# A change to a kernel

A Trainium2 kernel in Tile for eight cores. Each change is traced through the code before it is run; then its result is given, and at the end why.

## The inputs

From the reference program:

~~~python
kernel_name = 'mk_prb_d2_jaxref_r8_f5b2c4'
~~~

The reference program's inputs, by name, type and shape, before any split over the cores:

~~~text
L0_attn_x: bfloat16 [16, 256, 128]
L0_attn_Wq: bfloat16 [128, 128]
L0_attn_Wk: bfloat16 [128, 128]
L0_attn_Wv: bfloat16 [128, 128]
L0_attn_Wo: bfloat16 [128, 128]
L0_ffn_Wg: bfloat16 [128, 8]
L0_ffn_bg: bfloat16 [8]
L0_ffn_W1: bfloat16 [8, 128, 512]
L0_ffn_b1: bfloat16 [8, 512]
L0_ffn_W2: bfloat16 [8, 512, 128]
L0_ffn_b2: bfloat16 [8, 128]
L1_attn_w_qkv: bfloat16 [128, 384]
L1_attn_w_proj: bfloat16 [128, 128]
L1_attn_b_proj: bfloat16 [128]
L1_ffn_W_r: bfloat16 [128, 128]
L1_ffn_W_k: bfloat16 [128, 128]
L1_ffn_W_v: bfloat16 [128, 128]
L1_ffn_mu_r: bfloat16 [128]
L1_ffn_mu_k: bfloat16 [128]
~~~

## The kernel

This version passes the check below. Lines that stand in the diff are not repeated here, as marked.

~~~python
import ml_dtypes
import numpy as np
from concourse import mybir
BF = mybir.dt.bfloat16
F32 = mybir.dt.float32
ACTF = mybir.ActivationFunctionType
ALU = mybir.AluOpType
ET = mybir.EngineType
NT = 4
P = 128
E = 8
HB = 4
NH = 16
DH = 8
def input_shard_spec():
    return {"L0_attn_x": (("core_a", "core_b", "hbm"), None, None)}
def _constants():
    p = np.arange(P)
    ident = np.eye(P, dtype=np.float32)
    swap = (p // 8) * 8 + (p % 8 + 4) % 8
    perm = np.zeros((P, P), np.float32)
    perm[swap, p] = 1.0
    cmask = ((p % 64)[:, None] <= np.arange(64)[None, :]).astype(np.float32)
    bdm = ((p // DH)[:, None, None] == np.arange(NH)[None, :, None]) * np.ones((1, 1, 9))
    bdm = bdm.reshape(P, 144).astype(np.float32)
    hm = (((p // 8) % 4)[:, None] == np.arange(4)[None, :]).astype(np.float32)
    half = DH // 2
    inv = (np.float32(10000.0) ** (-np.arange(half, dtype=np.float32) / np.float32(half))).astype(np.float32)
    ang = (np.arange(256, dtype=np.float32)[:, None] * inv[None, :]).astype(np.float32)
    c = np.cos(ang).T
    s = np.sin(ang).T
    d = p % 8
    cos = c[d % 4]
    sin = s[d % 4] * np.where(d < 4, -1.0, 1.0)[:, None]
    blob = np.concatenate([ident, perm, hm, cmask, bdm, cos, sin], axis=1)
    return blob.astype(ml_dtypes.bfloat16)
def kernel(tc, ins, outs):
    nc = tc.nc
    out = outs[0]
    V, A, G, T, S = nc.vector, nc.scalar, nc.gpsimd, nc.tensor, nc.sync
    blob_np = _constants()
    blob_d = nc.inline_tensor(blob_np, name="cst_blob")
    NB = blob_np.shape[1]
    from contextlib import ExitStack
    with ExitStack() as ctx:
# ... lines 46 to 66 stand in the diff
                in_=ins["L0_attn_x"].rearrange("b (p m) f -> p b (m f)", m=2))
    blob = cst.tile([P, NB], BF, name="blob")
    A.dma_start(out=blob[:], in_=blob_d[:, :])
    A.preload_act_table_set("natural_log_exp_and_others")
    names7 = ["L0_attn_Wk", "L0_attn_Wq", "L0_attn_Wv", "L0_attn_Wo", "L1_ffn_W_r", "L1_ffn_W_k", "L1_ffn_W_v"]
    wraw = cst.tile([P, 7, P], BF, name="wraw")
    for i in range(3):
        S.dma_start(out=wraw[:, i, :], in_=ins[names7[i]][:, :])
    wg = cst.tile([P, E], BF, name="wg")
    S.dma_start(out=wg[:], in_=ins["L0_ffn_Wg"][:, :])
    b1r = cst.tile([E, 512], BF, name="b1r")
    S.dma_start(out=b1r[:], in_=ins["L0_ffn_b1"][:, :])
    w1 = cst.tile([P, E, 512], BF, name="w1")
    w2 = cst.tile([P, E, HB, P], BF, name="w2")
    S.dma_start(out=w1[:, 0, :], in_=ins["L0_ffn_W1"][0])
    S.dma_start(out=wraw[:, 3, :], in_=ins[names7[3]][:, :])
    bg = cst.tile([P, E], BF, name="bg")
    S.dma_start(out=bg[:], in_=ins["L0_ffn_bg"][:].unsqueeze(0).broadcast_to([P, E]))
    S.dma_start(out=w2[:, 0], in_=ins["L0_ffn_W2"][0].rearrange("(p b) f -> p b f", b=HB))
    b2 = cst.tile([P, P], BF, name="b2")
    for e in range(1, E):
        S.dma_start(out=w1[:, e, :], in_=ins["L0_ffn_W1"][e])
        S.dma_start(out=w2[:, e], in_=ins["L0_ffn_W2"][e].rearrange("(p b) f -> p b f", b=HB))
    G.memset(b2[:], 0.0)
    S.dma_start(out=b2[0:E, :], in_=ins["L0_ffn_b2"][:, :])
    for i in range(4, 7):
        S.dma_start(out=wraw[:, i, :], in_=ins[names7[i]][:, :])
    mu = cst.tile([P, 2], BF, name="mu")
    S.dma_start(out=mu[:, 0:1], in_=ins["L1_ffn_mu_r"][:].unsqueeze(1))
    S.dma_start(out=mu[:, 1:2], in_=ins["L1_ffn_mu_k"][:].unsqueeze(1))
    wqkv = cst.tile([P, 3 * P], BF, name="wqkv")
    S.dma_start(out=wqkv[:], in_=ins["L1_attn_w_qkv"][:, :])
    wproj = cst.tile([P, P], BF, name="wproj")
    S.dma_start(out=wproj[:], in_=ins["L1_attn_w_proj"][:, :])
    bproj = cst.tile([P, P], BF, name="bproj")
    G.memset(bproj[:], 0.0)
    S.dma_start(out=bproj[0:1, :], in_=ins["L1_attn_b_proj"][:].unsqueeze(0))
    o = 0
    ident = blob[:, o:o + P]; o += P
    perm = blob[:, o:o + P]; o += P
    hmb = blob[:, o:o + 4]; o += 4
    cmask = blob[:, o:o + 64]; o += 64
    bdm = blob[:, o:o + 144]; o += 144
    cosT = blob[:, o:o + 256]; o += 256
    sinT = blob[:, o:o + 256]; o += 256
    dmy = cst.tile([P, 512], BF, name="dmy")
    V.memset(dmy[:], 0.0)
    eps_t = cst.tile([P, 1], F32, name="eps_t")
    V.memset(eps_t[:], 1e-5)
    neg1 = cst.tile([P, 1], F32, name="neg1")
    V.memset(neg1[:], -1.0)
    vm = cst.tile([P, NT, NH, 2, 9], BF, name="vm")
    G.memset(vm[:], 0.0)
    for c in range(2):
        G.memset(vm[64 * c:64 * c + 64, :, :, c, 8:9], 1.0)
    ones_row = cst.tile([P, P], BF, name="ones_row")
    G.memset(ones_row[:], 0.0)
    G.memset(ones_row[0:1, :], 1.0)
    ones_all = cst.tile([P, 512], BF, name="ones_all")
# ... lines 126 to 133 stand in the diff
    G.tensor_copy(hm[:], hmb)
    def warm(n, cols=512):
# ... lines 136 to 183 stand in the diff
    def w1_mm(i):
        e, hb = divmod(i, HB)
        h_ps = ph.tile([P, 512], F32, name="h_ps", tag="h")
        T.matmul(h_ps[:], w1[:, e].rearrange("f (p b) -> f b p", b=HB)[:, hb, :], xnT_f, start=True, stop=True)
# ... lines 188 to 230 stand in the diff
        return ap.unsqueeze(2).broadcast_to([P, NT, E])
    G.tensor_tensor(tmpg[:], lgr[:, 4, :].unsqueeze(1).broadcast_to([P, NT, E]), bt(mv0[:, :, 0]), ALU.mult)
# ... lines 233 to 263 stand in the diff
        V.tensor_scalar(qm[:, jj, :], qT[:], hm[:, jj:jj + 1], None, ALU.mult)
    msk = wk.tile([P, NT, E], F32, name="msk")
    V.tensor_tensor(msk[:], lg[:], bt(top[:, :, 1]), ALU.is_ge)
    em = wk.tile([P, NT, E], F32, name="em")
    V.tensor_tensor(em[:], eg[:], msk[:], ALU.mult)
    sums = wk.tile([P, 2, NT], F32, name="sums")
    V.tensor_reduce(sums[:, 0, :], eg[:], mybir.AxisListType.X, ALU.add)
    V.tensor_reduce(sums[:, 1, :], em[:], mybir.AxisListType.X, ALU.add)
    den = wk.tile([P, NT], F32, name="den")
    V.scalar_tensor_tensor(den[:], sums[:, 0, :], 1e-8, sums[:, 1, :], ALU.mult, ALU.add)
    V.reciprocal(den[:], den[:])
    sel = wk.tile([P, NT, E], F32, name="sel")
    V.tensor_tensor(sel[:], em[:], bt(den[:, :]), ALU.mult)
    selb = wk.tile([P, NT, E], BF, name="selb")
    V.tensor_copy(selb[:], sel[:])
    kvm = []
    for b in range(2):
        st_ps = pm.tile([P, 3, 144], F32, name="st_ps", tag="m")
        parts = [(2 * b, 0), (2 * b, 1), (2 * b + 1, 0)]
        for ci in range(3):
            for n in range(ci + 1):
                t, c = parts[n]
                T.matmul(st_ps[:, ci, :], ktok[:, t, :], vm[:, t, :, c, :], start=(n == 0), stop=(n == ci))
# ... lines 287 to 295 stand in the diff
    yy = {}
    def u_score(b, g):
        def f():
            s_ps = pm.tile([P, 2, 4, 64], F32, name="s_ps", tag="m")
            rows = slice(32 * g, 32 * g + 32)
            for j in range(2):
                for c in range(2):
                    tok = (2 * b + j) * P + 64 * c
                    T.matmul(s_ps[64 * c:64 * c + 64, j], kT[rows, tok:tok + 64], qm[rows, :, tok:tok + 64],
                             start=True, stop=True)
            V.tensor_tensor(sT[b][:, g].rearrange("p j q t -> p (j q) t"),
# ... lines 307 to 322 stand in the diff
                    continue
                tok = t * P + 64 * c
                T.matmul(at_ps[rows, c, :], qT[:, tok:tok + 64], kvm[b][:, ci - 1, :],
                         start=False, stop=(c == 1))
            if j == 1:
                av = at_ps.rearrange("p c (h n) -> p (c h) n", n=9)
                rec = wk.tile([P, 32], F32, name=f"rec{b}")
                V.tensor_scalar(rec[:], av[:, :, 8], 1e-6, None, ALU.max)
                V.reciprocal(rec[:], rec[:])
                y = wk.tile([P, 32, 8], BF, name=f"y{b}")
                V.tensor_tensor(y[:], av[:, :, 0:8], rec.unsqueeze(2).broadcast_to([P, 32, 8]), ALU.mult)
                yy[b] = y
        return f
    def u_yT(b):
        def f():
            yT_ps = pm.tile([P, 2, 2, 64], BF, name="yT_ps", tag="m")
            for c in range(2):
                T.transpose(yT_ps[:, c].rearrange("p j t -> p (j t)"),
                            yy[b][:, 16 * c:16 * c + 16, :].rearrange("p h e -> p (h e)"), ident)
            V.tensor_copy(yT[:, b].rearrange("p (j c t) -> p c j t", c=2, j=2), yT_ps[:])
        return f
    def u_wo(b):
        def f():
            for m in range(2):
# ... lines 347 to 355 stand in the diff
            T.transpose(selT_ps[:, t, :], selb[:, t, :], ident)
        V.tensor_copy(selT[0:E], selT_ps[:])
    def u_b2():
        for t in range(NT):
            T.matmul(X2[:, t, :], selT[:, t, :], b2[:], start=False, stop=False)
    def u_wo_T():
        wo_ps = pm.tile([P, P], BF, name="wo_ps", tag="m")
        T.transpose(wo_ps[:], wraw[:, 3, :], ident)
        V.tensor_copy(wT[:, WO, :], wo_ps[:])
    wf = cst.tile([P, 5, P], BF, name="wf")
    def u_w4():
        w4_ps = pm.tile([P, 3, P], BF, name="w4_ps", tag="m")
        for i in range(3):
            T.transpose(w4_ps[:, i, :], wraw[:, 4 + i, :], ident)
        w4 = wk.tile([P, 3, P], BF, name="w4")
        V.tensor_copy(w4[:], w4_ps[:])
        mu1 = cst.tile([P, 2], F32, name="mu1")
        G.tensor_scalar(mu1[:], mu[:], -1.0, 1.0, ALU.mult, ALU.add)
        muf = cst.tile([P, 2], F32, name="muf")
        G.tensor_copy(muf[:], mu[:])
        for i in range(2):
            G.tensor_scalar(wf[:, 2 * i, :], w4[:, i, :], muf[:, i:i + 1], 1.0, ALU.mult, ALU.mult)
            G.tensor_scalar(wf[:, 2 * i + 1, :], w4[:, i, :], mu1[:, i:i + 1], 1.0, ALU.mult, ALU.mult)
# ... lines 379 to 390 stand in the diff
        if hb == 0:
# ... lines 392 to 519 stand in the diff
~~~

## The check

Each version is built for the chip and then run in the instruction-level simulator with its race detector on. The run must end, and the outputs must be finite and agree with the reference within bounds. A version can fail by a data race, a semaphore race, a deadlock, NaN or inf, wrong values, a read of memory that it has not written, or a refusal by the build. The simulator fills memory that was never written with NaN and refuses most reads of bytes that still belong to an earlier tile. Tile gives a tile its slot at its first write; tiles of one tag take their slots in the order in which the code first writes them, while other ready work may be reordered; a deadlock over slots is found when the kernel is built.

## Change 1, to the kernel above

~~~diff
--- before.py
+++ after.py
@@ -46,21 +46,22 @@
         cst = ctx.enter_context(tc.sbuf_pool(name="cst", bufs=1))
         wk = ctx.enter_context(tc.sbuf_pool(name="wk", bufs=1))
         mo = ctx.enter_context(tc.sbuf_pool(name="mo", bufs=3))
-        ph = ctx.enter_context(tc.psum_pool(name="ph", bufs=2))
+        ph = ctx.enter_context(tc.psum_pool(name="ph", bufs=3))
         po = ctx.enter_context(tc.psum_pool(name="po", bufs=2))
         px = ctx.enter_context(tc.psum_pool(name="px", bufs=1))
-        pm = ctx.enter_context(tc.psum_pool(name="pm", bufs=3))
+        pm = ctx.enter_context(tc.psum_pool(name="pm", bufs=2))
         with tc.manual_schedule():
-            fin = body(tc, nc, ins, cst, wk, mo, ph, po, px, pm, blob_d, NB, V, A, G, T, S)
-        every = wk.tile([P, 8, NT * P], BF, name="every")
-        finf = fin.rearrange("p t f -> p (t f)")
-        with tc.collective(replica_groups=[list(range(8))], shared_outs=[every[:]], sems=1) as cc:
-            (recv,) = cc.sems
-            cc.remote_dma_broadcast_einops(every[:], finf, remote_sem=recv, repeat="R p f -> S p R f")
-            cc.wait_inc(recv, 16, acquire=[every[:]])
-        for r in range(8):
-            S.dma_start(out=out[2 * r:2 * r + 2].rearrange("b (p m) f -> p b (m f)", m=2),
-                        in_=every[:, r, :].rearrange("p (b f) -> p b f", b=2))
+            fins = body(tc, nc, ins, cst, wk, mo, ph, po, px, pm, blob_d, NB, V, A, G, T, S)
+        every = [wk.tile([P, 8, 2 * P], BF, name=f"every{b}") for b in range(2)]
+        with tc.collective(replica_groups=[list(range(8))], shared_outs=[every[0][:], every[1][:]], sems=2) as cc:
+            for b in range(2):
+                cc.remote_dma_broadcast_einops(every[b][:], fins[b].rearrange("p m f -> p (m f)"),
+                                               remote_sem=cc.sems[b], repeat="R p f -> S p R f")
+            for b in range(2):
+                cc.wait_inc(cc.sems[b], 16, acquire=[every[b][:]])
+        ov = out.rearrange("(r b) (p m) f -> b p r (m f)", b=2, m=2)
+        for b in range(2):
+            (S if b == 0 else A).dma_start(out=ov[b], in_=every[b][:])
 def body(tc, nc, ins, cst, wk, mo, ph, po, px, pm, blob_d, NB, V, A, G, T, S):
     x_sb = cst.tile([P, NT, P], BF, name="x_sb")
     S.dma_start(out=x_sb.rearrange("p (b m) f -> p b (m f)", m=2),
@@ -126,8 +127,8 @@
     G.memset(ones_all[:], 1.0)
     selT = wk.tile([P, NT, P], BF, name="selT")
     G.memset(selT[:], 0.0)
-    v1 = wk.tile([P, NT, 2, P], BF, name="v1")
-    G.memset(v1[:, :, 1, :], 1.0)
+    v1 = wk.tile([P, NT, NH, 9], BF, name="v1")
+    G.memset(v1[:, :, :, 8:9], 1.0)
     xs = wk.tile([P, 2, 257], BF, name="xs")
     G.memset(xs[:, :, 0:1], 0.0)
     hm = cst.tile([P, 4], F32, name="hm")
@@ -136,48 +137,50 @@
         for _ in range(n):
             d_ps = ph.tile([P, 512], F32, name="d_ps", tag="h")
             T.matmul(d_ps[:, 0:cols], dmy[:, 0:P], dmy[:, 0:cols], start=True, stop=True)
-    warm(9)
+    warm(5)
     def ln_half(src, st, mv, b):
         for t in (2 * b, 2 * b + 1):
             V.bn_stats(out=st[:, t, :], in_=src(t))
         for t in (2 * b, 2 * b + 1):
             V.bn_aggr(out=mv[:, t, :], in_=st[:, t, :])
-    def rstd_half(mv, rs, b):
-        r = rs[:, 2 * b:2 * b + 2]
-        A.activation(r, mv[:, 2 * b:2 * b + 2, 1], ACTF.Ln, bias=eps_t[:])
-        A.activation(r, r, ACTF.Exp, scale=-0.5)
     st0 = wk.tile([P, NT, 6], F32, name="st0")
     mv0 = wk.tile([P, NT, 2], F32, name="mv0")
     rs0 = wk.tile([P, NT], F32, name="rs0")
-    nb0 = wk.tile([P, 2], F32, name="nb0")
     xn = wk.tile([P, NT, P], BF, name="xn")
     for b in range(2):
         ln_half(lambda t: x_sb[:, t, :], st0, mv0, b)
-        rstd_half(mv0, rs0, b)
-    for t in (0, 1):
+        r = rs0[:, 2 * b:2 * b + 2]
+        A.activation(r, mv0[:, 2 * b:2 * b + 2, 1], ACTF.Ln, bias=eps_t[:])
+        A.activation(r, r, ACTF.Exp, scale=-0.5)
+    for t in range(NT):
         V.tensor_scalar(xn[:, t, :], x_sb[:, t, :], mv0[:, t, 0:1], rs0[:, t:t + 1], ALU.subtract, ALU.mult)
-    V.scalar_tensor_tensor(nb0[:], mv0[:, 2:4, 0], -1.0, rs0[:, 2:4], ALU.mult, ALU.mult)
-    for t in (2, 3):
-        A.activation(xn[:, t, :], x_sb[:, t, :], ACTF.Identity, bias=nb0[:, t - 2:t - 1], scale=rs0[:, t:t + 1])
-    xT_ps = pm.tile([P, NT, P], BF, name="xT_ps", tag="m")
+    xT_ps = ph.tile([P, NT, P], BF, name="xT_ps", tag="h")
     for t in range(NT):
         T.transpose(xT_ps[:, t, :], x_sb[:, t, :], ident)
+    xT = wk.tile([P, NT, P], BF, name="xT")
+    A.copy(xT[:], xT_ps[:])
+    warm(2)
     wT = cst.tile([P, 6, P], BF, name="wT")
     WK, WKR, WQ, WQR, WV, WO = range(6)
     wt_ps = po.tile([P, 8, P], BF, name="wt_ps", tag="o")
     for k, (i, m) in enumerate([(0, ident), (0, perm), (1, ident), (1, perm), (2, ident)]):
         T.transpose(wt_ps[:, k, :], wraw[:, i, :], m)
     A.copy(wT[:, 0:5, :], wt_ps[:, 0:5, :])
-    xnT_ps = pm.tile([P, NT, P], BF, name="xnT_ps", tag="m")
+    lg_ps = po.tile([P, 5, E], F32, name="lg_ps", tag="o")
+    for t in range(NT):
+        T.matmul(lg_ps[:, t, :], xT[:, t, :], wg[:], start=True, stop=True)
+    T.matmul(lg_ps[:, 4, :], ones_all[:, 0:P], wg[:], start=True, stop=True)
+    lgr = wk.tile([P, 5, E], F32, name="lgr")
+    A.copy(lgr[:], lg_ps[:])
     xnT = wk.tile([P, 2, 256], BF, name="xnT")
     for b in range(2):
-        for t in (2 * b, 2 * b + 1):
-            T.transpose(xnT_ps[:, t, :], xn[:, t, :], ident)
-        V.tensor_copy(xnT[:, b].rearrange("f (p m) -> f m p", m=2), xnT_ps[:, 2 * b:2 * b + 2, :])
+        xnT_ps = pm.tile([P, 2, P], BF, name="xnT_ps", tag="m")
+        for m in range(2):
+            T.transpose(xnT_ps[:, m, :], xn[:, 2 * b + m, :], ident)
+        V.tensor_copy(xnT[:, b].rearrange("f (p m) -> f m p", m=2), xnT_ps[:])
     xnT_f = xnT.rearrange("p b t -> p (b t)")
-    xT = wk.tile([P, NT, P], BF, name="xT")
-    def proj(w, name):
-        pa = pm.tile([P, 2, 256], F32, name=name, tag="m")
+    def proj(pool, tag, w, name):
+        pa = pool.tile([P, 2, 256], F32, name=name, tag=tag)
         T.matmul(pa.rearrange("p b t -> p (b t)"), wT[:, w, :], xnT_f, start=True, stop=True)
         return pa
     h_tiles = {}
@@ -188,43 +191,6 @@
         h_tiles[i] = h_ps
     def tab(t):
         return t.unsqueeze(1).broadcast_to([P, 2, 256])
-    pak = proj(WK, "pak")
-    pbk = proj(WKR, "pbk")
-    paq = proj(WQ, "paq")
-    w1_mm(0)
-    w1_mm(1)
-    m1k = wk.tile([P, 2, 256], F32, name="m1k")
-    V.tensor_tensor(m1k[:], pak[:], tab(cosT), ALU.mult)
-    pbq = proj(WQR, "pbq")
-    m2k = wk.tile([P, 2, 256], F32, name="m2k")
-    V.tensor_tensor(m2k[:], pbk[:], tab(sinT), ALU.mult)
-    uk = wk.tile([P, 512], F32, name="uk")
-    V.scalar_tensor_tensor(uk[:], m1k.rearrange("p b t -> p (b t)"), 1.0, m2k.rearrange("p b t -> p (b t)"),
-                           ALU.add, ALU.add)
-    A.copy(xT[:], xT_ps[:])
-    cq = wk.tile([P, 2, 2, 256], BF, name="cq")
-    A.copy(cq[:, 0], paq[:])
-    lg_ps = po.tile([P, 5, E], F32, name="lg_ps", tag="o")
-    for t in range(NT):
-        T.matmul(lg_ps[:, t, :], xT[:, t, :], wg[:], start=True, stop=True)
-    T.matmul(lg_ps[:, 4, :], ones_all[:, 0:P], wg[:], start=True, stop=True)
-    A.copy(cq[:, 1], pbq[:])
-    v_ps = pm.tile([P, NT, P], F32, name="v_ps", tag="m")
-    for t in range(NT):
-        T.matmul(v_ps[:, t, :], xnT_f[:, t * P:(t + 1) * P], wT[:, WV, :], start=True, stop=True)
-    m1q = wk.tile([P, 2, 256], BF, name="m1q")
-    V.tensor_tensor(m1q[:], cq[:, 0], tab(cosT), ALU.mult)
-    ek = wk.tile([P, 512], F32, name="ek")
-    A.activation(ek[:], uk[:], ACTF.Exp, bias=neg1[:])
-    m2q = wk.tile([P, 2, 256], BF, name="m2q")
-    V.tensor_tensor(m2q[:], cq[:, 1], tab(sinT), ALU.mult)
-    uq = wk.tile([P, 512], F32, name="uq")
-    V.scalar_tensor_tensor(uq[:], m1q.rearrange("p b t -> p (b t)"), 1.0, m2q.rearrange("p b t -> p (b t)"),
-                           ALU.add, ALU.add)
-    kT = wk.tile([P, 512], BF, name="kT")
-    V.scalar_tensor_tensor(kT[:], uk[:], 1.0, ek[:], ALU.max, ALU.min)
-    lgr = wk.tile([P, 5, E], F32, name="lgr")
-    V.tensor_copy(lgr[:], lg_ps[:])
     lg = wk.tile([P, NT, E], F32, name="lg")
     tmpg = wk.tile([P, NT, E], F32, name="tmpg")
     def bt(ap):
@@ -233,31 +199,68 @@
     G.tensor_tensor(lg[:], lgr[:, 0:4, :], tmpg[:], ALU.subtract)
     G.tensor_tensor(lg[:], lg[:], bt(rs0[:, :]), ALU.mult)
     G.tensor_tensor(lg[:], lg[:], bg.unsqueeze(1).broadcast_to([P, NT, E]), ALU.add)
-    eq = wk.tile([P, 512], F32, name="eq")
-    A.activation(eq[:], uq[:], ACTF.Exp, bias=neg1[:])
-    for c in range(2):
-        sl = slice(64 * c, 64 * c + 64)
-        A.copy(vm[sl, :, :, c, 0:8], v_ps[sl].rearrange("p t (h e) -> p t h e", e=8))
+    pak = proj(pm, "m", WK, "pak")
+    pbk = proj(ph, "h", WKR, "pbk")
+    paq = proj(ph, "h", WQ, "paq")
+    pbq = proj(ph, "h", WQR, "pbq")
+    cq = wk.tile([P, 3, 2, 256], BF, name="cq")
+    A.copy(cq[:, 2], pbk[:])
+    A.copy(cq[:, 0], paq[:])
+    A.copy(cq[:, 1], pbq[:])
+    m1k = wk.tile([P, 2, 256], BF, name="m1k")
+    V.tensor_tensor(m1k[:], pak[:], tab(cosT), ALU.mult)
+    m2k = wk.tile([P, 2, 256], BF, name="m2k")
+    V.tensor_tensor(m2k[:], cq[:, 2], tab(sinT), ALU.mult)
+    def usum(m1, m2, name):
+        u_ps = pm.tile([P, 512], F32, name=name, tag="m")
+        T.matmul(u_ps[:], ones_row[:], ones_all[:], start=True, stop=False)
+        T.matmul(u_ps[:], ident, m1.rearrange("p b t -> p (b t)"), start=False, stop=False)
+        T.matmul(u_ps[:], ident, m2.rearrange("p b t -> p (b t)"), start=False, stop=True)
+        return u_ps
+    v_ps = po.tile([P, NT, P], F32, name="v_ps", tag="o")
+    for t in range(NT):
+        T.matmul(v_ps[:, t, :], xnT_f[:, t * P:(t + 1) * P], wT[:, WV, :], start=True, stop=True)
+    uk = usum(m1k, m2k, "uk")
+    m1q = wk.tile([P, 2, 256], BF, name="m1q")
+    V.tensor_tensor(m1q[:], cq[:, 0], tab(cosT), ALU.mult)
+    m2q = wk.tile([P, 2, 256], BF, name="m2q")
+    V.tensor_tensor(m2q[:], cq[:, 1], tab(sinT), ALU.mult)
     top = wk.tile([P, NT, 8], F32, name="top")
     for t in range(NT):
         V.max(top[:, t, :], lg[:, t, :])
     sh = wk.tile([P, NT, E], F32, name="sh")
     V.tensor_tensor(sh[:], lg[:], bt(top[:, :, 0]), ALU.subtract)
+    uq = usum(m1q, m2q, "uq")
+    ek = wk.tile([P, 512], F32, name="ek")
+    A.activation(ek[:], uk[:], ACTF.Exp, bias=neg1[:])
     eg = wk.tile([P, NT, E], F32, name="eg")
     A.activation(eg[:], sh[:], ACTF.Exp)
+    eq = wk.tile([P, 512], F32, name="eq")
+    A.activation(eq[:], uq[:], ACTF.Exp, bias=neg1[:])
+    kT = wk.tile([P, 512], BF, name="kT")
+    V.scalar_tensor_tensor(kT[:], uk[:], 1.0, ek[:], ALU.max, ALU.min)
+    b1_ps = po.tile([P, HB, E], BF, name="b1_ps", tag="o")
+    for hb in range(HB):
+        T.transpose(b1_ps[:, hb, :], b1r.rearrange("e (p b) -> e b p", b=HB)[:, hb, :], ident[0:E, 0:E])
+    b1T = cst.tile([P, HB, E], F32, name="b1T")
+    V.tensor_copy(b1T[:], b1_ps[:])
+    w1_mm(0)
+    w1_mm(1)
+    w1_mm(2)
+    X2 = px.tile([P, NT, P], F32, name="X2")
+    X2f = X2.rearrange("p t f -> p (t f)")
+    T.matmul(X2f, ident, x_sb.rearrange("p t f -> p (t f)"), start=True, stop=False)
+    for c in range(2):
+        sl = slice(64 * c, 64 * c + 64)
+        (V.tensor_copy if c == 0 else A.copy)(vm[sl, :, :, c, 0:8], v_ps[sl].rearrange("p t (h e) -> p t h e", e=8))
+    kt_ps = pm.tile([P, NT, P], BF, name="kt_ps", tag="m")
+    for t in range(NT):
+        T.transpose(kt_ps[:, t, :], kT[:, t * P:(t + 1) * P], ident)
     qT = wk.tile([P, 512], BF, name="qT")
     V.scalar_tensor_tensor(qT[:], uq[:], 1.0, eq[:], ALU.max, ALU.min)
     qm = wk.tile([P, 4, 512], BF, name="qm")
     G.tensor_scalar(qm[:, 2, :], qT[:], hm[:, 2:3], 1.0, ALU.mult, ALU.mult)
     G.tensor_scalar(qm[:, 3, :], qT[:], hm[:, 3:4], 1.0, ALU.mult, ALU.mult)
-    b1_ps = po.tile([P, HB, E], BF, name="b1_ps", tag="o")
-    for hb in range(HB):
-        T.transpose(b1_ps[:, hb, :], b1r.rearrange("e (p b) -> e b p", b=HB)[:, hb, :], ident[0:E, 0:E])
-    b1T = cst.tile([P, HB, E], F32, name="b1T")
-    A.copy(b1T[:], b1_ps[:])
-    kt_ps = pm.tile([P, NT, P], BF, name="kt_ps", tag="m")
-    for t in range(NT):
-        T.transpose(kt_ps[:, t, :], kT[:, t * P:(t + 1) * P], ident)
     ktok = wk.tile([P, NT, P], BF, name="ktok")
     V.tensor_copy(ktok[:], kt_ps[:])
     for jj in (0, 1):
@@ -287,9 +290,6 @@
         km = wk.tile([P, 3, 144], BF, name=f"kvm{b}")
         V.tensor_tensor(km[:], st_ps[:], bdm.unsqueeze(1).broadcast_to([P, 3, 144]), ALU.mult)
         kvm.append(km)
-    X2 = px.tile([P, NT, P], F32, name="X2")
-    X2f = X2.rearrange("p t f -> p (t f)")
-    T.matmul(X2f, ident, x_sb.rearrange("p t f -> p (t f)"), start=True, stop=False)
     yT = wk.tile([P, 2, 256], BF, name="yT")
     sT = [wk.tile([P, 4, 2, 4, 64], BF, name=f"sT{b}") for b in range(2)]
     at = {}
@@ -307,16 +307,18 @@
                             s_ps.rearrange("p j q t -> p (j q) t"),
                             cmask.unsqueeze(1).broadcast_to([P, 8, 64]), ALU.mult)
         return f
-    def u_av(b, j):
+    def u_av(b, j, half):
         def f():
-            if j == 0:
+            if j == 0 and half == 0:
                 at[b] = pm.tile([P, 2, 144], F32, name="at_ps", tag="m")
             at_ps = at[b]
             t = 2 * b + j
             rows = slice(64 * j, 64 * j + 64)
-            for h in range(NH):
+            for h in range(8 * half, 8 * half + 8):
                 T.matmul(at_ps[rows, :, 9 * h:9 * h + 9], sT[b][:, h // 4, j, h % 4, :], vm[:, t, h],
                          start=(h == 0), stop=False)
+            if half == 0:
+                return
             for c in range(2):
                 ci = 2 * j + c
                 if ci == 0:
@@ -347,9 +349,8 @@
                 T.matmul(X2[:, 2 * b + m, :], yT[:, b].rearrange("p (t m) -> p m t", m=2)[:, m, :], wT[:, WO, :],
                          start=False, stop=(b == 1 and m == 1))
             if b == 1:
-                V.tensor_copy(xa[:], X2[:])
+                fold()
         return f
-    xa = wk.tile([P, NT, P], F32, name="xa")
     def u_selT():
         selT_ps = pm.tile([E, NT, P], BF, name="selT_ps", tag="m")
         for t in range(NT):
@@ -379,12 +380,17 @@
         G.tensor_scalar(wf[:, 4, :], w4[:, 2, :], 0.5, 1.0, ALU.mult, ALU.mult)
     units = {
         0: [u_score(0, 0)], 1: [u_score(0, 1)], 2: [u_score(0, 2)], 3: [u_score(0, 3)],
-        4: [u_wo_T], 5: [u_av(0, 0)], 7: [u_av(0, 1)], 8: [u_selT],
-        9: [u_score(1, 0)], 10: [u_yT(0)], 11: [u_score(1, 1)], 12: [u_wo(0)], 13: [u_score(1, 2)], 14: [u_b2],
-        15: [u_score(1, 3)], 17: [u_av(1, 0)], 19: [u_av(1, 1)], 21: [u_yT(1)], 23: [u_wo(1)], 25: [u_w4],
+        4: [u_wo_T], 5: [u_av(0, 0, 0)], 6: [u_av(0, 0, 1)], 7: [u_av(0, 1, 0)], 8: [u_av(0, 1, 1)],
+        9: [u_selT], 10: [u_score(1, 0)], 11: [u_score(1, 1)], 12: [u_yT(0)], 13: [u_score(1, 2)], 14: [u_wo(0)],
+        15: [u_score(1, 3)], 16: [u_b2], 17: [u_av(1, 0, 0)], 18: [u_av(1, 0, 1)], 19: [u_av(1, 1, 0)],
+        20: [u_av(1, 1, 1)], 21: [u_w4], 22: [u_yT(1)], 24: [u_wo(1)],
     }
     x2 = wk.tile([P, NT, P], F32, name="x2")
-    acc = None
+    run = {"acc": None}
+    def fold():
+        na = mo.tile([P, NT, P], F32, name="acc")
+        V.tensor_tensor(na[:], X2[:], run["acc"][:], ALU.add)
+        run["acc"] = na
     NS = E * HB
     for i in range(NS):
         e, hb = divmod(i, HB)
@@ -392,128 +398,145 @@
             hT = mo.tile([P, HB, 512], BF, name="hT")
             o_ps = po.tile([P, NT, P], F32, name="o_ps", tag="o")
         A.activation(hT[:, hb, :], h_tiles[i][:], ACTF.Gelu_apprx_tanh, bias=b1T[:, hb, e:e + 1])
-        if i + 2 < NS:
-            w1_mm(i + 2)
+        if i + 3 < NS:
+            w1_mm(i + 3)
         hv = hT[:, hb, :].rearrange("h (b p m) -> h b m p", b=2, m=2)
         for t in range(NT):
             T.matmul(o_ps[:, t, :], hv[:, t // 2, t % 2, :], w2[:, e, hb, :],
                      start=(hb == 0 and t == 0), stop=(hb == HB - 1 and t == NT - 1))
         if hb == HB - 1:
-            sb = sel[:, :, e].unsqueeze(2).broadcast_to([P, NT, P])
-            if e < E - 1:
+            if e < E - 2:
                 sc = mo.tile([P, NT, P], F32, name="sc")
-                V.tensor_tensor(sc[:], o_ps[:], sb, ALU.mult)
-                if acc is None:
-                    acc = sc
+                V.tensor_tensor(sc[:], o_ps[:], sel[:, :, e].unsqueeze(2).broadcast_to([P, NT, P]), ALU.mult)
+                if e == 0:
+                    run["acc"] = sc
                 else:
                     na = mo.tile([P, NT, P], F32, name="acc")
-                    G.tensor_tensor(na[:], acc[:], sc[:], ALU.add)
-                    acc = na
-                if e == E - 2:
-                    na = mo.tile([P, NT, P], F32, name="acc")
-                    G.tensor_tensor(na[:], acc[:], xa[:], ALU.add)
-                    acc = na
+                    G.tensor_tensor(na[:], run["acc"][:], sc[:], ALU.add)
+                    run["acc"] = na
+            elif e == E - 2:
+                na = mo.tile([P, NT, P], F32, name="acc")
+                for t in range(NT):
+                    V.scalar_tensor_tensor(na[:, t, :], o_ps[:, t, :], sel[:, t, e:e + 1], run["acc"][:, t, :],
+                                           ALU.mult, ALU.add)
+                run["acc"] = na
         for u in units.get(i, []):
             u()
-    A.preload_act_table_set("natural_log_exp_and_others")
-    bankA = po.tile([P, NT, P], F32, name="k_ps", tag="o")
-    T.matmul(bankA.rearrange("p t f -> p (t f)"), ones_row[:], ones_all[:], start=True, stop=False)
-    q_ps = pm.tile([P, 2, 256], F32, name="q_ps", tag="m")
-    T.matmul(q_ps.rearrange("p b t -> p (b t)"), ones_row[:], ones_all[:], start=True, stop=False)
-    T.matmul(X2f, ones_row[:], bproj.unsqueeze(1).broadcast_to([P, NT, P]), start=True, stop=False)
+    acc = run["acc"]
+    A.preload_act_table_set("exp_and_others")
+    onesN = ones_all[:]
+    bp = bproj.unsqueeze(1).broadcast_to([P, 2, P])
+    def kq_bank():
+        t = po.tile([P, 4, P], F32, name="kq", tag="o")
+        T.matmul(t.rearrange("p t f -> p (t f)"), ones_row[:], onesN, start=True, stop=False)
+        return t
+    kq = [kq_bank()]
+    T.matmul(X2[:, 0:2, :], ones_row[:], bp, start=True, stop=False)
     st1 = wk.tile([P, NT, 6], F32, name="st1")
     mv1 = wk.tile([P, NT, 2], F32, name="mv1")
     rs1 = wk.tile([P, NT], F32, name="rs1")
-    nb1 = wk.tile([P, 2], F32, name="nb1")
     xb = wk.tile([P, NT, P], BF, name="xb")
     for b in range(2):
         for t in (2 * b, 2 * b + 1):
             V.scalar_tensor_tensor(x2[:, t, :], o_ps[:, t, :], sel[:, t, E - 1:E], acc[:, t, :], ALU.mult, ALU.add)
         ln_half(lambda t: x2[:, t, :], st1, mv1, b)
-        rstd_half(mv1, rs1, b)
-    for t in (0, 1):
+        G.tensor_scalar(rs1[:, 2 * b:2 * b + 2], mv1[:, 2 * b:2 * b + 2, 1], 1e-5, -0.5, ALU.add, ALU.pow)
+    for t in range(NT):
         V.tensor_scalar(xb[:, t, :], x2[:, t, :], mv1[:, t, 0:1], rs1[:, t:t + 1], ALU.subtract, ALU.mult)
-    V.scalar_tensor_tensor(nb1[:], mv1[:, 2:4, 0], -1.0, rs1[:, 2:4], ALU.mult, ALU.mult)
-    for t in (2, 3):
-        A.activation(xb[:, t, :], x2[:, t, :], ACTF.Identity, bias=nb1[:, t - 2:t - 1], scale=rs1[:, t:t + 1])
-    xbT_ps = pm.tile([P, NT, P], BF, name="xbT_ps", tag="m")
+    def nat(b, j):
+        return xs[:, b, 1 + j * P:1 + j * P + P]
+    def par(ap, m):
+        return ap.rearrange("p (t m) -> p m t", m=2)[:, m, :]
+    warm(6)
     v1_ps = ph.tile([P, NT, P], F32, name="v1_ps", tag="h")
+    for b in range(2):
+        xbT_ps = pm.tile([P, 2, P], BF, name="xbT_ps", tag="m")
+        for m in range(2):
+            T.transpose(xbT_ps[:, m, :], xb[:, 2 * b + m, :], ident)
+        A.copy(xs[:, b, 1:257].rearrange("f (p m) -> f m p", m=2), xbT_ps[:])
+        if b == 0:
+            kq.append(kq_bank())
+        for j in range(2):
+            T.matmul(kq[b][:, j, :], nat(b, j), wqkv[:, P:2 * P], start=False, stop=False)
+        T.matmul(kq[b][:, 2:4, :].rearrange("p t f -> p (t f)"), wqkv[:, 0:P], xs[:, b, 1:257], start=False, stop=True)
+        for j in range(2):
+            T.matmul(v1_ps[:, 2 * b + j, :], nat(b, j), wqkv[:, 2 * P:3 * P], start=True, stop=True)
     kk_ps = ph.tile([P, 2, 256], F32, name="kk_ps", tag="h")
-    r_ps = po.tile([P, NT, P], F32, name="r_ps", tag="o")
+    for b in range(2):
+        T.matmul(kk_ps[:, b, :], wf[:, 2, :], xs[:, b, 1:257], start=True, stop=False)
+        T.matmul(kk_ps[:, b, :], wf[:, 3, :], xs[:, b, 0:256], start=False, stop=True)
     k1 = wk.tile([P, NT, P], BF, name="k1")
     q1 = wk.tile([P, 2, 256], BF, name="q1")
     ek1 = wk.tile([P, NT, P], F32, name="ek1")
     eq1 = wk.tile([P, 2, 256], F32, name="eq1")
     ka = wk.tile([P, 2, 256], BF, name="ka")
-    kvs = wk.tile([P, 2, 2, P], BF, name="kvs")
-    y1 = wk.tile([P, 2, 256], BF, name="y1")
+    kr = wk.tile([P, 2, 256], BF, name="kr")
     th = wk.tile([P, NT, P], F32, name="th")
-    bd8 = bdm.rearrange("p (h n) -> p h n", n=9)[:, :, 0:8]
-    def nat(b, j):
-        return xs[:, b, 1 + j * P:1 + j * P + P]
-    def par(ap, m):
-        return ap.rearrange("p (t m) -> p m t", m=2)[:, m, :]
-    for b in range(2):
-        for t in (2 * b, 2 * b + 1):
-            T.transpose(xbT_ps[:, t, :], xb[:, t, :], ident)
-        dst = xs[:, b, 1:257].rearrange("f (p m) -> f m p", m=2)
-        if b == 0:
-            V.tensor_copy(dst, xbT_ps[:, 0:2, :])
-        else:
-            A.copy(dst, xbT_ps[:, 2:4, :])
+    for b in range(2):
+        ts = slice(2 * b, 2 * b + 2)
+        A.activation(ek1[:, ts, :], kq[b][:, 0:2, :], ACTF.Exp, bias=neg1[:])
+        V.scalar_tensor_tensor(k1[:, ts, :], kq[b][:, 0:2, :], 1.0, ek1[:, ts, :], ALU.max, ALU.min)
+        A.copy(v1[:, ts, :, 0:8], v1_ps[:, ts, :].rearrange("p t (h e) -> p t h e", e=8))
+    for b in range(2):
+        qv = kq[b][:, 2:4, :].rearrange("p t f -> p (t f)")
+        A.activation(eq1[:, b], qv, ACTF.Exp, bias=neg1[:])
+    A.activation(kr[:], kk_ps[:], ACTF.Relu)
+    G.tensor_tensor(ka[:], kr[:], kr[:], ALU.mult)
+    kvp = []
+    for b in range(2):
+        kv_ps = pm.tile([P, 144], F32, name="kv_ps", tag="m")
         for j in range(2):
-            T.matmul(bankA[:, 2 * b + j, :], nat(b, j), wqkv[:, P:2 * P], start=False, stop=(b == 1 and j == 1))
-        T.matmul(q_ps[:, b, :], wqkv[:, 0:P], xs[:, b, 1:257], start=False, stop=(b == 1))
-        for j in range(2):
-            T.matmul(v1_ps[:, 2 * b + j, :], nat(b, j), wqkv[:, 2 * P:3 * P], start=True, stop=True)
-    for b in range(2):
-        T.matmul(kk_ps[:, b, :], wf[:, 2, :], xs[:, b, 1:257], start=True, stop=False)
-        T.matmul(kk_ps[:, b, :], wf[:, 3, :], xs[:, b, 0:256], start=False, stop=True)
+            t = 2 * b + j
+            T.matmul(kv_ps[:], k1[:, t, :], v1[:, t].rearrange("p h e -> p (h e)"), start=(j == 0), stop=(j == 1))
+        kvp.append(kv_ps)
+    r_ps = ph.tile([P, NT, P], F32, name="r_ps", tag="h")
     for t in range(NT):
         b, m = t // 2, t % 2
         T.matmul(r_ps[:, t, :], par(xs[:, b, 1:257], m), wf[:, 0, :], start=True, stop=False)
         T.matmul(r_ps[:, t, :], par(xs[:, b, 0:256], m), wf[:, 1, :], start=False, stop=True)
-    for b in range(2):
-        ts = slice(2 * b, 2 * b + 2)
-        A.activation(ek1[:, ts, :], bankA[:, ts, :], ACTF.Exp, bias=neg1[:])
-        V.scalar_tensor_tensor(k1[:, ts, :], bankA[:, ts, :], 1.0, ek1[:, ts, :], ALU.max, ALU.min)
-        V.tensor_copy(v1[:, ts, 0, :], v1_ps[:, ts, :])
-        A.activation(eq1[:, b], q_ps[:, b], ACTF.Exp, bias=neg1[:])
-        V.scalar_tensor_tensor(q1[:, b], q_ps[:, b], 1.0, eq1[:, b], ALU.max, ALU.min)
-    kv_ps = pm.tile([P, 2, 2, P], F32, name="kv_ps", tag="m")
-    for b in range(2):
-        for j in range(2):
-            t = 2 * b + j
-            T.matmul(kv_ps[:, b].rearrange("p a f -> p (a f)"), k1[:, t, :], v1[:, t].rearrange("p a f -> p (a f)"),
-                     start=(j == 0), stop=(j == 1))
-    for b in range(2):
-        V.tensor_tensor(kvs[:, b].rearrange("p a (h e) -> p a h e", e=8),
-                        kv_ps[:, b].rearrange("p a (h e) -> p a h e", e=8),
-                        bd8.unsqueeze(1).broadcast_to([P, 2, NH, 8]), ALU.mult)
-    kr = wk.tile([P, 2, 256], BF, name="kr")
-    A.activation(kr[:], kk_ps[:], ACTF.Relu)
-    V.tensor_tensor(ka[:], kr[:], kr[:], ALU.mult)
+    kv1 = wk.tile([P, 2, 144], BF, name="kv1")
+    for b in range(2):
+        V.tensor_tensor(kv1[:, b, :], kvp[b][:], bdm, ALU.mult)
+        qv = kq[b][:, 2:4, :].rearrange("p t f -> p (t f)")
+        V.scalar_tensor_tensor(q1[:, b], qv, 1.0, eq1[:, b], ALU.max, ALU.min)
     A.activation(th[:], r_ps[:], ACTF.Tanh, scale=0.5)
-    nd = []
-    for b in range(2):
-        n_ps = pm.tile([P, 2, 256], F32, name="n_ps", tag="m")
-        T.matmul(n_ps[:, 1, :], kvs[:, b, 1, :], q1[:, b], start=True, stop=True)
-        T.matmul(n_ps[:, 0, :], kvs[:, b, 0, :], q1[:, b], start=True, stop=True)
-        nd.append(n_ps)
-    kv2_ps = po.tile([P, NT, P], F32, name="kv2_ps", tag="o")
+    at1 = []
+    for b in range(2):
+        a_ps = po.tile([P, 2, 144], F32, name="a_ps", tag="o")
+        for m in range(2):
+            T.matmul(a_ps[:, m, :], par(q1[:, b], m), kv1[:, b, :], start=True, stop=True)
+        at1.append(a_ps)
+    kv2_ps = ph.tile([P, NT, P], F32, name="kv2_ps", tag="h")
     for t in range(NT):
         b, m = t // 2, t % 2
         T.matmul(kv2_ps[:, t, :], par(ka[:, b], m), wf[:, 4, :], start=True, stop=True)
-    rq = wk.tile([P, 2, 256], F32, name="rq")
-    for b in range(2):
-        V.reciprocal(rq[:, b], nd[b][:, 1, :])
-        V.tensor_tensor(y1[:, b], nd[b][:, 0, :], rq[:, b], ALU.mult)
+    pj1 = pm.tile([P, 2, P], F32, name="pj1", tag="m")
+    T.matmul(pj1[:], ones_row[:], bp, start=True, stop=False)
+    pj = [X2[:, 0:2, :], pj1[:]]
+    y1T = wk.tile([P, NT, P], BF, name="y1T")
+    for b in range(2):
+        av = at1[b].rearrange("p m (h n) -> p (m h) n", n=9)
+        rec = wk.tile([P, 32], F32, name=f"rq{b}")
+        V.reciprocal(rec[:], av[:, :, 8])
+        y = wk.tile([P, 32, 8], BF, name=f"y1{b}")
+        V.tensor_tensor(y[:], av[:, :, 0:8], rec.unsqueeze(2).broadcast_to([P, 32, 8]), ALU.mult)
+        yv = y.rearrange("p (m h) e -> p m (h e)", m=2)
+        yT_ps = ph.tile([P, 2, P], BF, name="y1T_ps", tag="h")
         for m in range(2):
-            T.matmul(X2[:, 2 * b + m, :], par(y1[:, b], m), wproj[:], start=False, stop=(b == 1 and m == 1))
+            T.transpose(yT_ps[:, m, :], yv[:, m, :], ident)
+        A.copy(y1T[:, 2 * b:2 * b + 2, :], yT_ps[:])
+        for m in range(2):
+            T.matmul(pj[b][:, m, :], y1T[:, 2 * b + m, :], wproj[:], start=False, stop=(m == 1))
     ff = wk.tile([P, NT, P], F32, name="ff")
-    V.scalar_tensor_tensor(ff[:], th[:], 1.0, kv2_ps[:], ALU.add, ALU.mult)
     f2 = wk.tile([P, NT, P], F32, name="f2")
-    G.tensor_tensor(f2[:], ff[:], x2[:], ALU.add)
-    fin = wk.tile([P, NT, P], BF, name="fin")
-    V.tensor_tensor(fin[:], X2[:], f2[:], ALU.add)
-    return fin
+    fins = []
+    for b in range(2):
+        ts = slice(2 * b, 2 * b + 2)
+        V.scalar_tensor_tensor(ff[:, ts, :], th[:, ts, :], 1.0, kv2_ps[:, ts, :], ALU.add, ALU.mult)
+        G.tensor_tensor(f2[:, ts, :], ff[:, ts, :], x2[:, ts, :], ALU.add)
+    for b in range(2):
+        ts = slice(2 * b, 2 * b + 2)
+        fin = wk.tile([P, 2, P], BF, name=f"fin{b}")
+        V.tensor_tensor(fin[:], pj[b], f2[:, ts, :], ALU.add)
+        fins.append(fin)
+    return fins
~~~

### Trace

1. Hunks, in order.
- Pools: `ph` 2→3, `pm` 3→2, `po` 2, `px` 1. The exchange splits into `every[0]`, `every[1]`, two semaphores and two output DMAs.
- `v1` becomes `[P, NT, NH, 9]`, with ones in column 8.
- Prologue: `warm(5)`, all `xn` on V, `xT_ps` in `ph`, gate logits earlier, `xnT_ps` per batch.
- `proj` takes a pool; `usum` adds on the PE in PSUM; `v_ps` moves to `po`; `X2` is seeded earlier; `w1_mm(2)` is added.
- `u_av` splits in halves; `fold` replaces `xa`; the unit table moves; the expert sum changes at e=6.
- Tail: `kq` banks, `rs1` by `pow` on G, token-major attention, `pj`, `fins`.

2. Banks: 3+2+1+2 = 8, each tile at most 2 KiB (`s_ps` 2·4·64·4 = 2048; `kq` 4·128·4 = 2048). The Trainium skill gives PSUM 8 banks of 2 KiB per partition, so the pools fill it exactly.

3. `ph` prologue. Five `d_ps`, `xT_ps`, two `d_ps`, then `pbk`, `paq`, `pbq` on three slots. `w1_mm(0..2)` reuses those after `A.copy(cq[:, 2], pbk[:])`, `cq[:, 0]` and `cq[:, 1]`; all three copies precede the first gelu on A and need only PE work already issued. In the loop at i=0, gelu reads h0 and `w1_mm(3)` takes its slot; at i=15 h18 follows h15; at i=28 h31 follows h28. Three live tiles, three slots.

4. `pm` with two slots: `xnT_ps`×2, `pak`, `uk`, `uq`, `kt_ps`, `st_ps`×2. `uk` takes the slot of the second `xnT_ps`, already copied. `uq` needs `pak` released by the `m1k` multiply, which V issues before `m1q`. `kt_ps` needs `uk` released by `ek` and `kT`, and its transposes read `kT` anyway. No cycle.

5. Could `at_ps` starve the units? It lives over units 5–8 and 17–20. Unit 4's `wo_ps` precedes; between, units 5–8 open nothing else. Unit 16 writes only `X2`. `selT` moved to 9, before `u_b2` at 16. `u_w4` at 21 and `u_yT(1)` at 22 follow the end of 20. One of two slots always turns over.

6. `u_av` halves: h=0 alone has `start=True`, on rows 64j..64j+63. For j=1 it clears quadrants 2 and 3 only, leaving j=0's rows. h=8..15 write fresh columns, and the `kvm` products then add. Half 0 returns before them, half 1 runs them, so each is added once.

7. `usum`: `ones_row` has only row 0 at one, so its product with `ones_all` is 1 everywhere; the identity products add `m1` and `m2`. That is the former `(m1 + 1.0) + m2`. One group per bank, one `start`. The fp32 `m1k`, `m2k` are now bf16, a rounding comparable to that of `m1q`.

8. Gate path: `lgr` is written by `A.copy(lgr[:], lg_ps[:])` before G's `tmpg`; `xT` by the copy before the `lg_ps` matmuls. `rs0` has both halves from the loop. G touches SBUF only.

9. `po` prologue: `wt_ps`, `lg_ps`, `v_ps`, `b1_ps`, `o_ps(0)`. `v_ps` waits for the `wT` copy, `b1_ps` for `lgr`, `o_ps(0)` for the `b1T` copy, all issued earlier. The two `vm` copies read halves 0–63 and 64–127 on V and A, which are distinct quadrants.

10. Expert sum. e=0 sets `acc` to `sc`; e=1..5 add on G. At i=24 (e=6, hb=0) `u_wo(1)` closes `X2` and calls `fold`, which is defined by then and finds acc through e=5. At i=27 e=6 is added with `sel[:, t, e:e+1]`; e=7 enters through `x2`. Every term appears once. `acc` tiles number seven over three slots, each read by the next writer. One PSUM input per V instruction.

11. Tail `po`: `o_ps(7)` holds one slot, `kq[0]` takes the other (e=6, released at i=27). `kq[1]` waits for the four `x2` reads; V reaches all of them without later PE work, since `rs1` comes from G. `a_ps` 0 and 1 need `kq[0]` and `kq[1]` free: last readers are `q1[:, 0]` and `q1[:, 1]`, both before them and resting on `eq1`. V's `kv1` needs only `kv_ps`, issued on the PE before `a_ps`. It drains.

12. Tail `ph`: six `d_ps`, `v1_ps`, `kk_ps`, `r_ps`, `kv2_ps`, two `y1T_ps`. `kv2_ps` follows the `v1` copies, `y1T_ps` 0 follows `kr`, and 1 follows `th`; A issues `kr` and `th` before the `y1T` copies. Tail `pm`: `xbT_ps`×2, `kv_ps`×2, `pj1`, which waits for `kv1[:, 0]`. No wait points forward.

13. Could a `start` erase an open group? `kq` has one `start` over the bank, then `start=False` on k and q columns. `X2[:, 0:2, :]` is restarted after `fold` read the bank; columns 2:4 are unused now. `kk_ps` and `r_ps` close each group before the next `start`. `a_ps` and `v1_ps` use single matmuls, whose data survives a clear of bits, as the Trainium skill says bits and not bytes are cleared.

14. Values: `v1` column 8 comes from the G memset, 0:8 from A. `kv_ps` is `[128, 144]`, masked by `bdm` of the same layout, so column 8 of each head gives the denominator. `par(q1[:, b], m)` selects tokens 2p+m, matching `x2`. Merge `p m (h n) -> p (m h) n` is sound: 144 = 16·9. `y` is `[P, 32, 8]`, transposed per m, then projected. Bias enters `X2` and `pj1` through `bp`.

15. `rs1` = (var + 1e-5)^(-0.5), SBUF in and out. Whether GpSimd accepts `ALU.pow` the Trainium skill does not say; no printed line rejects it. The set `exp_and_others` covers Exp and, by the Trainium skill's table, tanh and relu; no Ln or Identity remains in the tail.

16. Exchange: `cc.sems[b]` belongs to one broadcast each, waited once at 16, with `acquire=[every[b][:]]`, as formerly for one. Could an increment of b=1 satisfy the wait of b=0? Distinct semaphores exclude it. `ov[b]` is `[128, 8, 256]`, equal to `every[b]`; output rows are 2r+b. The output DMAs on S and A write disjoint rows.

17. Names: `y10`, `y11`, `rq0`, `rq1` do not meet `y0`, `y1`, `rec0`, `rec1`. `every` keeps 8192 bytes in total.

18. No fault found. The riskiest new access is the attention denominator read from `a_ps`, closed by the ones in `G.memset(v1[:, :, :, 8:9], 1.0)` with `bdm`; the residual doubt lies with `pow` on G and the two-output collective. The forecast is a pass.

Verdict before the run: it passes the check (chance of passing: 83 in 100).

### Result

The version was refused by the build.

~~~text
AssertionError: tensor_scalar on nc.gpsimd: op0=add and op1=pow must each be one of bypass, add, subtract, mult, max, min, is_equal, is_gt, is_ge, is_le, is_lt, the Pool engine's TENSOR_SCALAR op set (neuron-cc: NCC_IXCG966 "Instruction engine check failed (Pool)"; a bit-vector op pair is a Vector-engine-only form there, NCC_IBIR766). not_equal and the bit-vector ops run on nc.vector.tensor_scalar; divide, pow, mod and abs_max on neither engine's tensor_scalar
~~~

## Trying a fix

The message rejects a `tensor_scalar` on `nc.gpsimd` with op0=add and op1=pow, because `pow` is outside the Pool op set. The change set this off in `G.tensor_scalar(rs1[:, 2 * b:2 * b + 2], mv1[:, 2 * b:2 * b + 2, 1], 1e-5, -0.5, ALU.add, ALU.pow)`, the only printed use of `pow`. The other printed G `tensor_scalar` calls use `mult` or `add`. The message bars `pow` from Vector's form too, so moving the line to V is no cure. A repair must supply (var + 1e-5)^(-0.5) from legal operations: on A, `Ln` with bias `eps_t`, then `Exp` with scale -0.5, as the prologue does for `rs0`. Since `Ln` returns to the tail, the preload names `natural_log_exp_and_others` again, as in the passing version.

~~~diff
--- before.py
+++ after.py
@@ -424,5 +424,5 @@
             u()
     acc = run["acc"]
-    A.preload_act_table_set("exp_and_others")
+    A.preload_act_table_set("natural_log_exp_and_others")
     onesN = ones_all[:]
     bp = bproj.unsqueeze(1).broadcast_to([P, 2, P])
@@ -441,5 +441,7 @@
             V.scalar_tensor_tensor(x2[:, t, :], o_ps[:, t, :], sel[:, t, E - 1:E], acc[:, t, :], ALU.mult, ALU.add)
         ln_half(lambda t: x2[:, t, :], st1, mv1, b)
-        G.tensor_scalar(rs1[:, 2 * b:2 * b + 2], mv1[:, 2 * b:2 * b + 2, 1], 1e-5, -0.5, ALU.add, ALU.pow)
+        r = rs1[:, 2 * b:2 * b + 2]
+        A.activation(r, mv1[:, 2 * b:2 * b + 2, 1], ACTF.Ln, bias=eps_t[:])
+        A.activation(r, r, ACTF.Exp, scale=-0.5)
     for t in range(NT):
         V.tensor_scalar(xb[:, t, :], x2[:, t, :], mv1[:, t, 0:1], rs1[:, t:t + 1], ALU.subtract, ALU.mult)
~~~

The new lines repeat the prologue's `Ln` and `Exp` on two columns of `rs1`, so no `pow` remains. They add no tile. On A they stand before the `xs` copies and need only V's `mv1`, which rests on `x2`, so the slot of `kq[1]` still comes free. The passing version ran Relu and Tanh after the same preload. The remaining risk is a second refusal or race behind the first, most likely in the two-output collective or in the rearranged tail. Chance of passing: 83 in 100.

The patched version passed the check.

The run confirms that this version builds and passes the whole check, the two-semaphore exchange included; it was not run on a chip. The patch cures the fault: `rs1` now comes from instructions that the build accepts. It gives up the change's move of `rs1` from A to G and its `exp_and_others` preload. No run tested the preload line alone, so its need is not proven. The printed code shows no other place to mend.

## Why change 1 failed

The deciding rule comes from the build's message: the op set is tied to one instruction on one engine, and it is tested when the instruction is built, so the assertion fires at the first trip, b=0, whatever the data. Before the change `rstd_half` computed both `rs0` and `rs1` on A, and no instruction used `pow`; the `tensor_scalar` calls on G used only accepted ops.

On a chip. The build refuses this version, so no program exists and nothing reaches a chip.

The trace in hindsight. Step 15 had the line in hand. It found that "no printed line rejects it" and took the lack of a printed rule as permission. Step 18 named the doubt again and still forecast a pass.

The printed code offered a warning, not a proof. Every other printed `G.tensor_scalar` uses only `ALU.mult` and `ALU.add`, and `ALU.pow` appears in no other printed instruction, so the changed line was a pairing of op and engine without a precedent. Someone who knows the Pool op set could have refused it from that line alone.

Step 18's other doubt, the two-output collective, was unfounded for the check: the patched version kept it and passed. Step 11 gives a wrong ground for a true statement: V reaches the four `x2` reads because those lines read only `o_ps`, `sel` and `acc`, and V first uses `rs1` in the `xb` lines after them. Which engine computes `rs1` does not matter there.

To carry over. When a change gives an engine's `tensor_scalar` an ALU op that the passing code never uses there, check both ops against that engine's accepted set for that instruction; an op that exists in `ALU` is not thereby legal in that instruction on every engine, or on any: by the message, `pow` is legal in `tensor_scalar` on neither Pool nor Vector.
